# A change to a kernel

A Trainium2 kernel in Tile for eight cores. Each change is traced through the code before it is run; then its result is given, and at the end why.

## The inputs

From the reference program:

~~~python
kernel_name = 'mk_cond_resid_d2_seqx_r4_d364fd'
~~~

The reference program's inputs, by name, type and shape, before any split over the cores:

~~~text
x: bfloat16 [32, 256, 256]
cond_1024: bfloat16 [32, 256]
L0_cond_router_w: bfloat16 [8, 256]
L0_cond_router_t_w: bfloat16 [8, 256]
L0_cond_router_bias: bfloat16 [8]
L0_cond_sw1: bfloat16 [512, 256]
L0_cond_sw3: bfloat16 [512, 256]
L0_cond_sw2: bfloat16 [256, 512]
L0_cond_rw1: bfloat16 [8, 128, 256]
L0_cond_rw2: bfloat16 [8, 256, 128]
L1_cond_Wx: bfloat16 [256, 256]
L1_cond_Wh: bfloat16 [256, 256]
L1_cond_b: bfloat16 [256]
~~~

## The kernel

This version passes the check below.

~~~python
from concourse import mybir
import concourse.bass as bass
from concourse.libnrt import PhysicalAddress
from concourse.masks import make_identity
from concourse.replica_groups import get_dma_mask_from_physical
BF = mybir.dt.bfloat16
F32 = mybir.dt.float32
U32 = mybir.dt.uint32
ACT = mybir.ActivationFunctionType
OP = mybir.AluOpType
AX = mybir.AxisListType
ET = mybir.EngineType
NB, T, C, E = 4, 256, 256, 8
S, L, W = 8, 32, 10
BS = NB * S
NG = L // 4
TOL = 2.0**-7
CHUNKS = [(22, 2), (24, 4), (28, 4), (0, 4), (4, 4), (8, 4), (12, 4), (16, 4), (20, 2)]
NCH = len(CHUNKS)
RUNS = [(c, False) for c in CHUNKS[:3]] + [(c, True) for c in CHUNKS[3:]] + [(c, True) for c in [(22, 2), (24, 4), (28, 2), (30, 1), (31, 1)]]
NR = len(RUNS)
UNITS = [(0, 4), (4, 4), (8, 4), (12, 4), (16, 4), (20, 4), (24, 2), (26, 2), (28, 2), (30, 1), (31, 1)]
NU = len(UNITS)
GORD = [5, 6, 7, 0, 1, 2, 3, 4]
def input_shard_spec():
    r = ("core_a", "core_b", "hbm")
    return {"x": (r, None, None), "cond_1024": (r, None)}
def mask(src, dst):
    return get_dma_mask_from_physical(src.phys, dst.phys)
def kernel(tc, ins, outs):
    nc = tc.nc
    x, cond = ins["x"], ins["cond_1024"]
    out = outs[0]
    with (
        tc.sbuf_pool(name="const", bufs=1) as cp,
        tc.sbuf_pool(name="work", bufs=2) as wp,
        tc.tile_pool(name="dram", bufs=1, space=bass.MemoryType.DRAM) as dp,
    ):
        pid = nc.sync.partition_id()
        xT = cp.tile([128, 2, NB, T], BF, name="xT")
        w1T = cp.tile([128, 2, 512], BF, name="w1T")
        w3T = cp.tile([128, 2, 512], BF, name="w3T")
        r1T = [cp.tile([128, 2, 512], BF, name=f"r1T{q}") for q in range(2)]
        w2T = cp.tile([128, 4, 256], BF, name="w2T")
        r2T = cp.tile([128, 1, 2048], BF, name="r2T")
        r1 = ins["L0_cond_rw1"].rearrange("e h d -> (e h) d")
        nc.sync.dma_start_transpose(out=xT[:].rearrange("p k b t -> p k (b t)"), in_=x.rearrange("b t d -> (b t) d"))
        for q in range(2):
            nc.sync.dma_start_transpose(out=r1T[q][:], in_=r1[q * 512 : (q + 1) * 512, :])
        nc.sync.dma_start_transpose(out=w1T[:], in_=ins["L0_cond_sw1"][:, :])
        nc.sync.dma_start_transpose(out=w3T[:], in_=ins["L0_cond_sw3"][:, :])
        nc.sync.dma_start_transpose(out=w2T[:], in_=ins["L0_cond_sw2"][:, :])
        nc.sync.dma_start_transpose(out=r2T[:], in_=ins["L0_cond_rw2"].rearrange("e d h -> (e d) h"))
        rw = cp.tile([128, 256], BF, name="rw")
        rwT = cp.tile([128, 2, 32], BF, name="rwT")
        rbB = cp.tile([128, E], BF, name="rbB")
        wh = cp.tile([128, 2, 256], BF, name="wh")
        wx = cp.tile([128, 2, 256], BF, name="wx")
        bm = cp.tile([128, 256], BF, name="bm")
        every = cp.tile([128, NG, 8, 256], BF, name="every")
        mine = cp.tile([128, NG, 256], BF, name="mine")
        ones = cp.tile([128, 2 * BS], BF, name="ones")
        warm = cp.tile([128, 512], BF, name="warm")
        flags = cp.tile([128, 8, 1], F32, name="flags")
        gsb = cp.tile([128, 128], BF, name="gsb")
        ident = cp.tile([128, 128], BF, name="ident")
        iota = cp.tile([128, E], F32, name="iota")
        nc.vector.memset(rw[:], 0.0)
        nc.vector.memset(warm[:], 0.5)
        nc.vector.memset(bm[:], 0.0)
        nc.vector.memset(ones[:], 1.0)
        nc.vector.memset(gsb[:], 0.0)
        nc.scalar.dma_start(out=rw[0:8, :], in_=ins["L0_cond_router_w"][:, :])
        nc.scalar.dma_start(out=rw[8:16, :], in_=ins["L0_cond_router_t_w"][:, :])
        nc.scalar.dma_start(out=rw[16:20, :], in_=cond[:, :])
        nc.scalar.dma_start(out=bm[0:1, :], in_=ins["L1_cond_b"][:].unsqueeze(0))
        make_identity(nc, ident[:])
        nc.scalar.dma_start(out=rbB[:], in_=ins["L0_cond_router_bias"][:].unsqueeze(0).broadcast_to([128, E]))
        nc.scalar.preload_act_table_set("gelu_and_others")
        nc.sync.dma_start(out=wx[:], in_=ins["L1_cond_Wx"].rearrange("(k p) m -> p k m", p=128))
        nc.sync.dma_start(out=wh[:], in_=ins["L1_cond_Wh"].rearrange("(k p) m -> p k m", p=128))
        for e in range(E):
            nc.vector.memset(iota[:, e : e + 1], float(e))
        xv = xT[:].rearrange("p k b (s j) -> p k j (b s)", j=L)
        xc = cp.tile([128, 2, L, BS], BF, name="xc")
        x1 = cp.tile([128, 2, L, BS], BF, name="x1")
        hist = cp.tile([128, 2, L, BS], BF, name="hist")
        hm0 = cp.tile([128, 2, NB, S + 1], BF, name="hm0")
        condB = cp.tile([128, 2, 4, NB, S], BF, name="condB")
        gT = cp.tile([128, NG, E, 128], BF, name="gT")
        gd = dp.tile([NG * E, 128], BF, name="gd")
        def cols(t, k, j0, nj):
            return t[:, k, j0 : j0 + nj, :].rearrange("p j q -> p (j q)")
        with (
            tc.psum_pool(name="lps", bufs=4) as lp,
            tc.psum_pool(name="yps", bufs=1) as yp,
            tc.psum_pool(name="ops", bufs=1) as op_,
            tc.psum_pool(name="hps", bufs=1) as hp,
            tc.sbuf_pool(name="deep", bufs=NCH) as dpp,
        ):
            with tc.collective(replica_groups=[list(range(8))], shared_outs=[every[:], flags[:]], sems=NU + 1) as cc:
                cc.wait_entry_barrier(synchronizes=[])
                with tc.manual_schedule(engines={ET.PE, ET.Activation, ET.DVE}):
                    st = {}
                    def l0p():
                        return lp.tile([128, 512], F32, name="l0p", tag="l0p")
                    wm = l0p()
                    def heat(n):
                        for _ in range(n):
                            nc.tensor.matmul(wm[:], warm[:, 0:128], warm[:], start=True, stop=True)
                    heat(7)
                    def xcopy(n):
                        sl = slice(GORD[n] * 4, GORD[n] * 4 + 4)
                        (nc.scalar.copy if n % 2 else nc.vector.tensor_copy)(out=xc[:, :, sl, :], in_=xv[:, :, sl, :])
                    wps = op_.tile([128, 512], BF, name="op")[:, 0:64].rearrange("p (k n) -> p k n", k=2)
                    for k in range(2):
                        nc.tensor.transpose(wps[:, k, :], rw[:, k * 128 : (k + 1) * 128], ident[:, 0:32])
                    heat(2)
                    for n in range(8):
                        xcopy(n)
                    nc.vector.tensor_copy(out=rwT[:], in_=wps)
                    condT = rwT[:, :, 16:20]
                    for k in range(2):
                        nc.vector.tensor_copy(out=condB[:, k], in_=condT[:, k].unsqueeze(1).unsqueeze(3).broadcast_to([128, 4, NB, S]))
                    nc.vector.tensor_copy(out=hm0[:, :, :, 0], in_=condT)
                    def first(c, key, wT, post):
                        j0, nj = CHUNKS[c]
                        n = nj * BS
                        fs = []
                        for m in range(4):
                            for k in range(2):
                                def f(m=m, k=k):
                                    if m == 0 and k == 0:
                                        st[c, key] = l0p()
                                    nc.tensor.matmul(st[c, key][:, m * n : (m + 1) * n], wT[:, k, m * 128 : (m + 1) * 128], cols(xc, k, j0, nj), start=(k == 0), stop=(k == 1))
                                    if m == 3 and k == 1:
                                        post(st[c, key][:, 0 : 4 * n], n)
                                fs.append(f)
                        return fs
                    def fA(c):
                        def post(p, n):
                            tha = wp.tile([128, 512], BF, name="tha")[:, 0 : 4 * n]
                            nc.scalar.activation(tha, p, ACT.Tanh, scale=0.5)
                            u = wp.tile([128, 512], BF, name="u")[:, 0 : 4 * n]
                            nc.vector.scalar_tensor_tensor(u, tha, 1.0, p, OP.add, OP.mult)
                            st[c, "u"] = u
                        return first(c, "A", w1T, post)
                    def fG(c):
                        def post(p, n):
                            v = dpp.tile([128, 512], BF, name="v")[:, 0 : 4 * n]
                            nc.vector.scalar_tensor_tensor(v, st[c, "u"], 1.0 / 6.0, p, OP.mult, OP.mult)
                            st[c, "v"] = v
                        return first(c, "G", w3T, post)
                    def fR(c, q):
                        def post(p, n):
                            ge = dpp.tile([128, 512], BF, name=f"ge{q}")[:, 0 : 4 * n]
                            nc.scalar.activation(ge, p, ACT.Gelu)
                            st[c, "ge", q] = ge
                        return first(c, f"R{q}", r1T[q], post)
                    for f in fR(0, 0) + fR(1, 0):
                        f()
                    lg = yp.tile([128, 2, 128], F32, name="y")[:, 0, 0 : NG * E].rearrange("p (c e) -> p c e", e=E)
                    for k in range(2):
                        nc.tensor.matmul(lg, condB[:, k].rearrange("p j b s -> p (j b s)"), rwT[:, k, 8:16].unsqueeze(1).broadcast_to([128, NG, E]), start=(k == 0), stop=False, skip_group_check=True)
                    for g in GORD:
                        for k in range(2):
                            nc.tensor.matmul(lg[:, g, :], cols(xc, k, g * 4, 4), rwT[:, k, 0:8], start=False, stop=(k == 1), skip_group_check=True)
                    th = cp.tile([128, NG, E], F32, name="rth")
                    nc.scalar.activation(th[:], lg, ACT.Tanh, scale=0.5)
                    s = cp.tile([128, NG, E], F32, name="rs")
                    sel = cp.tile([128, NG, E], F32, name="rsel")
                    mx = cp.tile([128, NG, 8], F32, name="rmx")
                    ix = cp.tile([128, NG, 8], U32, name="rix")
                    fx = cp.tile([128, NG, 2], F32, name="rfx")
                    mk = cp.tile([128, NG, E], F32, name="rmk")
                    mk2 = cp.tile([128, NG, E], F32, name="rmk2")
                    ms = cp.tile([128, NG, E], F32, name="rms")
                    dn = cp.tile([128, NG], F32, name="rdn")
                    cz = cp.tile([128, NG], F32, name="rcz")
                    rc = cp.tile([128, NG], F32, name="rrc")
                    hf = cp.tile([128, NG], F32, name="rhf")
                    gt = cp.tile([128, NG, E], BF, name="rgt")
                    iob = iota[:].unsqueeze(1).broadcast_to([128, NG, E])
                    def seg0():
                        nc.vector.tensor_scalar(s[:], th[:], 0.5, 0.5, OP.mult, OP.add)
                        nc.vector.tensor_tensor(sel[:], s[:], rbB[:].unsqueeze(1).broadcast_to([128, NG, E]), OP.add)
                        for g in range(NG):
                            nc.vector.max(mx[:, g, :], sel[:, g, :])
                    def seg1():
                        for g in range(NG):
                            nc.vector.max_index(ix[:, g, :], mx[:, g, :], sel[:, g, :])
                        nc.vector.tensor_copy(out=fx[:], in_=ix[:, :, 0:2])
                    def seg2():
                        nc.vector.tensor_tensor(mk[:], iob, fx[:, :, 0:1].broadcast_to([128, NG, E]), OP.is_equal)
                        nc.vector.tensor_tensor(mk2[:], iob, fx[:, :, 1:2].broadcast_to([128, NG, E]), OP.is_equal)
                        nc.vector.tensor_tensor(mk[:], mk[:], mk2[:], OP.add)
                        nc.vector.tensor_tensor(ms[:], mk[:], s[:], OP.mult)
                        nc.vector.tensor_reduce(dn[:], ms[:], axis=AX.X, op=OP.add)
                    def seg3():
                        nc.vector.tensor_scalar(cz[:], dn[:], 1e-9, None, OP.is_gt)
                        nc.vector.tensor_scalar(rc[:], dn[:], 1e-9, None, OP.add)
                        nc.vector.reciprocal(rc[:], rc[:])
                        nc.vector.scalar_tensor_tensor(rc[:], rc[:], 1.0 / 3.0, cz[:], OP.mult, OP.mult)
                        nc.vector.tensor_scalar(hf[:], cz[:], -1.0 / 6.0, 1.0 / 6.0, OP.mult, OP.add)
                    def seg4():
                        nc.vector.tensor_tensor(ms[:], ms[:], rc[:].unsqueeze(2).broadcast_to([128, NG, E]), OP.mult)
                        nc.vector.tensor_tensor(mk[:], mk[:], hf[:].unsqueeze(2).broadcast_to([128, NG, E]), OP.mult)
                        nc.vector.tensor_tensor(gt[:], ms[:], mk[:], OP.add)
                    def route():
                        gps = op_.tile([128, 512], BF, name="op")[0:64, 0:128]
                        nc.tensor.transpose(gps, gt[:].rearrange("p c e -> p (c e)"), ident[:])
                        nc.vector.tensor_copy(out=gsb[0:64, :], in_=gps)
                        nc.sync.dma_start(out=gd[:], in_=gsb[0:64, :])
                        for g in GORD[2:] + [5]:
                            nc.sync.dma_start(out=gT[:, g], in_=gd[g * E : (g + 1) * E, :].rearrange("e t -> (e t)").unsqueeze(0).broadcast_to([128, E * 128]))
                    def bcast(c):
                        j0, nj = CHUNKS[c]
                        n = nj * BS
                        g, lo = j0 // 4, (j0 % 4) * BS
                        fs = []
                        for q in range(2):
                            for e in range(4):
                                def f(q=q, e=e):
                                    if e == 0:
                                        st[c, "bc", q] = l0p()
                                    i = g * E + q * 4 + e
                                    nc.tensor.matmul(st[c, "bc", q][:, e * n : (e + 1) * n], ident[:, i : i + 1].broadcast_to([128, 128]), gsb[:, lo : lo + n], start=True, stop=True)
                                fs.append(f)
                        return fs
                    def evac(c):
                        j0, nj = CHUNKS[c]
                        n = nj * BS
                        g, lo = j0 // 4, (j0 % 4) * BS
                        for q in range(2):
                            nc.scalar.copy(out=gT[:, g, q * 4 : q * 4 + 4, lo : lo + n], in_=st.pop((c, "bc", q))[:, 0 : 4 * n].rearrange("p (e t) -> p e t", e=4))
                    def gate(c):
                        j0, nj = CHUNKS[c]
                        n = nj * BS
                        g, lo = j0 // 4, (j0 % 4) * BS
                        for q in range(2):
                            hg = wp.tile([128, 512], BF, name=f"hg{q}")[:, 0 : 4 * n]
                            if (c, "bc", q) in st:
                                nc.vector.tensor_tensor(hg, st[c, "ge", q], st[c, "bc", q][:, 0 : 4 * n], OP.mult)
                            else:
                                nc.vector.tensor_tensor(hg.rearrange("p (e t) -> p e t", e=4), st[c, "ge", q].rearrange("p (e t) -> p e t", e=4), gT[:, g, q * 4 : q * 4 + 4, lo : lo + n], OP.mult)
                            st[c, "hg", q] = hg
                    def sY(c):
                        j0, nj = CHUNKS[c]
                        n = nj * BS
                        fs = []
                        parts = (0, 1, 2) if c < NCH - 1 else (1, 2, 0)
                        for part in parts:
                            for m in range(2):
                                for k in range(4):
                                    def f(part=part, m=m, k=k):
                                        if part == parts[0] and m == 0 and k == 0:
                                            st[c, "y"] = yp.tile([128, 2, 128], F32, name="y") if c < NCH - 1 else l0p()[:, 0:256].rearrange("p (m n) -> p m n", m=2)
                                        y = st[c, "y"]
                                        lo = m * 128
                                        if part == 0:
                                            lhsT, rhs = w2T[:, k, lo : lo + 128], st[c, "v"][:, k * n : (k + 1) * n]
                                        else:
                                            e = (part - 1) * 4 + k
                                            lhsT, rhs = r2T[:, 0, e * 256 + lo : e * 256 + lo + 128], st[c, "hg", part - 1][:, k * n : (k + 1) * n]
                                        nc.tensor.matmul(y[:, m, 0:n], lhsT, rhs, start=(part == parts[0] and m == 0 and k == 0), stop=(part == parts[2] and k == 3), skip_group_check=True)
                                        if part == parts[2] and m == 1 and k == 3:
                                            sl = slice(j0, j0 + nj)
                                            nc.vector.tensor_tensor(x1[:, :, sl, :], y[:, :, 0:n].rearrange("p m (j q) -> p m j q", j=nj), xc[:, :, sl, :], OP.add)
                                    fs.append(f)
                        return fs
                    bank = {}
                    def xw(r, par):
                        j0, nj = RUNS[r][0]
                        ns = len(range(par, nj, 2))
                        p = hp.tile([128, 2, 2, BS], F32, name=f"h{par}", tag=f"h{par}")
                        bank[r, par] = p
                        for m in range(2):
                            ms_ = slice(m * 128, (m + 1) * 128)
                            nc.tensor.matmul(p[:, 0:ns, m, :], bm[:, ms_], ones[:, 0 : ns * BS], start=(m == 0), stop=False, skip_group_check=True)
                            for k in range(2):
                                nc.tensor.matmul(p[:, 0:ns, m, :], wx[:, k, ms_], x1[:, k, j0 + par : j0 + nj : 2, :], start=False, stop=False, skip_group_check=True)
                    prev = [None]
                    def step(r, jj):
                        (j0, nj), main = RUNS[r]
                        j = j0 + jj
                        if jj < 2:
                            xw(r, jj)
                        p = bank[r, jj % 2]
                        if prev[0] is not None:
                            for k in range(2):
                                for m in range(2):
                                    nc.tensor.matmul(p[:, jj // 2, m, :], wh[:, k, m * 128 : (m + 1) * 128], prev[0][:, k], start=False, stop=(k == 1), skip_group_check=True)
                        src = p[:, jj // 2]
                        if main:
                            dst = nxt = hist[:, :, j, :]
                        elif j == L - 1:
                            dst, nxt = hm0[:, :, :, 1 : S + 1], hm0[:, :, :, 0:S]
                            src = src.rearrange("p m (b s) -> p m b s", s=S)
                        else:
                            dst = nxt = wp.tile([128, 2, BS], BF, name="hw")[:]
                        nc.scalar.activation(dst, src, ACT.Tanh)
                        prev[0] = nxt
                    def place(u):
                        j0, nj = UNITS[u]
                        b = j0 // 4
                        lo = (j0 - b * 4) * BS
                        return b, slice(lo, lo + nj * BS)
                    def early_out(u):
                        b, ps = place(u)
                        xh = wp.tile([128, 2, 128], BF, name="xh")
                        sl = slice(b * 4, b * 4 + 4)
                        nc.vector.tensor_tensor(xh[:], x1[:, :, sl, :].rearrange("p m j q -> p m (j q)"), hist[:, :, sl, :].rearrange("p m j q -> p m (j q)"), OP.add)
                        def fin():
                            p = op_.tile([128, 256], F32, name="op")
                            for m in range(2):
                                nc.tensor.matmul(p[:, m * 128 : (m + 1) * 128], xh[:, m], ident[:], start=(m == 0), stop=True, skip_group_check=True)
                            nc.vector.tensor_copy(out=mine[:, b, :], in_=p[:])
                        return fin
                    def late_x1(b):
                        st["o", b] = l0p()[:, 0:256]
                        for m in range(2):
                            nc.tensor.matmul(st["o", b][:, m * 128 : (m + 1) * 128], cols(x1, m, b * 4, 4), ident[:], start=(m == 0), stop=False, skip_group_check=True)
                        if b == NG - 1:
                            st["last"] = l0p()[:, 0:128]
                            nc.tensor.matmul(st["last"][96:128], x1[:, 1, L - 1, :], ident[:], start=True, stop=False, skip_group_check=True)
                    def late_out(u):
                        j0, nj = UNITS[u]
                        b, ps = place(u)
                        for m in range(2):
                            p = st["last"] if u == NU - 1 and m else st["o", b][:, m * 128 : (m + 1) * 128]
                            nc.tensor.matmul(p[ps], cols(hist, m, j0, nj), ident[:], start=False, stop=True, skip_group_check=True)
                        if u < NU - 1:
                            nc.vector.tensor_copy(out=mine[ps, b, :], in_=st["o", b][ps])
                        else:
                            nc.vector.tensor_copy(out=mine[ps, b, 0:128], in_=st["o", b][ps, 0:128])
                            nc.scalar.copy(out=mine[ps, b, 128:256], in_=st["last"][ps])
                    def R(c):
                        return fR(c, 0) + fR(c, 1)
                    pro = [seg0, seg1] + fR(2, 0) + fR(0, 1) + fR(1, 1) + fR(2, 1)
                    pro += fA(0) + [seg2] + fG(0) + R(3) + [seg3, seg4] + R(4) + R(5) + [route] + R(6) + bcast(0) + [lambda: gate(0)]
                    pro += bcast(1) + [lambda: evac(1)] + fA(1) + sY(0) + fG(1) + R(7)
                    for f in pro:
                        f()
                    extra = [fA(c) + fG(c) for c in range(2, NCH - 1)] + [R(NCH - 1), fA(NCH - 1) + fG(NCH - 1)]
                    emitted = 0
                    pend = None
                    for r in range(NR):
                        (j0, nj), main = RUNS[r]
                        items = []
                        if r + 1 < NCH:
                            gate(r + 1)
                            items = extra[r] + sY(r + 1)
                        for jj in range(nj):
                            k = -(-len(items) // (nj - jj))
                            for f in items[:k]:
                                f()
                            items = items[k:]
                            step(r, jj)
                            j = j0 + jj
                            if pend:
                                pend()
                                pend = None
                            if main and emitted < NU and j - 1 >= UNITS[emitted][0] + UNITS[emitted][1] - 1:
                                if UNITS[emitted][0] < 24:
                                    pend = early_out(emitted)
                                else:
                                    late_out(emitted)
                                emitted += 1
                            if main and j in (20, 21):
                                late_x1(j - 14)
                    late_out(NU - 1)
                    assert emitted == NU - 1
                    hb = hist[:, :, L - 1, :].rearrange("p m (b s) -> p m b s", s=S)[:, :, :, 0 : S - 1]
                    dif = cp.tile([128, 2, NB, S - 1], F32, name="dif")
                    okc = cp.tile([128, 1], F32, name="okc")
                    nc.vector.tensor_tensor(dif[:], hb, hm0[:, :, :, 1:S], OP.subtract)
                    nc.vector.tensor_tensor(dif[:], dif[:], dif[:], OP.mult)
                    nc.vector.tensor_scalar(dif[:], dif[:], TOL * TOL, None, OP.is_le)
                    nc.vector.tensor_reduce(okc[:], dif[:].rearrange("p m b s -> p (m b s)"), axis=AX.X, op=OP.min)
                for arm in tc.SwitchCoreId(engines=[ET.Pool], n=128):
                    base = arm.logical - arm.logical % 8
                    rank = arm.logical % 8
                    pas = [None] * 8
                    for k in range(8):
                        cand = PhysicalAddress(arm.pa.node_id, arm.pa.rid, k)
                        pas[cand.to_logical() - base] = cand
                    for u in range(NU):
                        b, ps = place(u)
                        cc.remote_dma(every[ps, b, rank, :], mine[ps, b, :], remote_sem=cc.sems[u], pid=pas[0].pnc, routing_id=pas[0].rid, dma_engine_mask=mask(arm.pa, pas[0]))
                    if rank == 0:
                        n = sum(mask(pas[r], pas[0]).bit_count() for r in range(8))
                        for u in range(NU):
                            b, ps = place(u)
                            cc.wait_inc(cc.sems[u], n, acquire=[every[ps, b]])
                cc.remote_dma_broadcast_einops(flags[:], okc[:], remote_sem=cc.sems[NU], repeat="R p f -> S p R f")
                cc.wait_inc(cc.sems[NU], 16, acquire=[flags[:]])
            ov = out.rearrange("(r b) (s j) d -> j (b s) r d", r=8, j=L)
            def store():
                with tc.If(pid == 0):
                    for u, (j0, nj) in enumerate(UNITS):
                        for jj in range(nj):
                            nc.sync.dma_start(out=ov[j0 + jj], in_=every[(j0 + jj) % 4 * BS : (j0 + jj) % 4 * BS + BS, j0 // 4])
            store()
            okm = cp.tile([128, 1], F32, name="okm")
            okb = cp.tile([128, 1], BF, name="okb")
            bad = cp.tile([1, 1], mybir.dt.int32, name="bad")
            nc.vector.tensor_reduce(okm[:], flags[:].rearrange("p r f -> p (r f)"), axis=AX.X, op=OP.min)
            nc.vector.tensor_copy(out=okb[:], in_=okm[:])
            tot = yp.tile([128, 2, 128], F32, name="y")
            nc.tensor.matmul(tot[0:1, 0, 0:1], okb[:], ones[:, 0:1], start=True, stop=True)
            nc.vector.tensor_scalar(bad[:], tot[0:1, 0, 0:1], 127.5, None, OP.is_lt)
            redo = nc.values_load(bad[0:1, 0:1], min_val=0, max_val=1)
            with tc.If(redo > 0):
                xs = cp.tile([128, 2, T, NB], BF, name="xs")
                hs = cp.tile([128, 2, T, NB], BF, name="hs")
                hc = cp.tile([128, 2, NB], BF, name="hc")
                for m in range(2):
                    nc.vector.tensor_copy(out=xs[:, m].rearrange("p (s j) b -> p s j b", s=S), in_=x1[:, m].rearrange("p j (b s) -> p s j b", s=S))
                nc.vector.tensor_copy(out=hc[:], in_=hm0[:, :, :, 0])
                with tc.For_i(0, T, 8) as t0:
                    for tt in range(8):
                        t = t0 + tt
                        p = hp.tile([128, 2, 2, BS], F32, name=f"h{tt % 2}", tag=f"h{tt % 2}")[:, 0, :, 0:NB]
                        for m in range(2):
                            ms_ = slice(m * 128, (m + 1) * 128)
                            nc.tensor.matmul(p[:, m, :], bm[:, ms_], ones[:, 0:NB], start=(m == 0), stop=False, skip_group_check=True)
                            for k in range(2):
                                nc.tensor.matmul(p[:, m, :], wx[:, k, ms_], xs[:, k, bass.ds(t, 1), :].rearrange("p o b -> p (o b)"), start=False, stop=False, skip_group_check=True)
                            for k in range(2):
                                nc.tensor.matmul(p[:, m, :], wh[:, k, ms_], hc[:, k], start=False, stop=(k == 1), skip_group_check=True)
                        nc.scalar.activation(hc[:], p, ACT.Tanh)
                        nc.vector.tensor_copy(out=hs[:, :, bass.ds(t, 1), :].rearrange("p m o b -> p m (o b)"), in_=hc[:])
                for m in range(2):
                    nc.vector.tensor_copy(out=hist[:, m].rearrange("p j (b s) -> p s j b", s=S), in_=hs[:, m].rearrange("p (s j) b -> p s j b", s=S))
                for b in range(NG):
                    p = op_.tile([128, 256], F32, name="op")
                    for m in range(2):
                        nc.tensor.matmul(p[:, m * 128 : (m + 1) * 128], cols(x1, m, b * 4, 4), ident[:], start=(m == 0), stop=False, skip_group_check=True)
                        nc.tensor.matmul(p[:, m * 128 : (m + 1) * 128], cols(hist, m, b * 4, 4), ident[:], start=False, stop=True, skip_group_check=True)
                    nc.vector.tensor_copy(out=mine[:, b, :], in_=p[:])
                with tc.collective(replica_groups=[list(range(8))], shared_outs=[every[:]], sems=1) as c2:
                    (rs2,) = c2.sems
                    tot_inc = 0
                    for b in range(NG):
                        tot_inc += c2.remote_dma_broadcast_einops(every[:, b], mine[:, b, :], remote_sem=rs2, repeat="R p f -> S p R f")
                    c2.wait_inc(rs2, tot_inc, acquire=[every[:]])
                store()
~~~

## The check

Each version is built for the chip and then run in the instruction-level simulator with its race detector on. The run must end, and the outputs must be finite and agree with the reference within bounds. A version can fail by a data race, a semaphore race, a deadlock, NaN or inf, wrong values, a read of memory that it has not written, or a refusal by the build. The simulator fills memory that was never written with NaN and refuses most reads of bytes that still belong to an earlier tile. Tile gives a tile its slot at its first write; tiles of one tag take their slots in the order in which the code first writes them, while other ready work may be reordered; a deadlock over slots is found when the kernel is built. The race detector takes semaphore waits and drains, with what follows from them, as order. Queue order serves between TensorE's matmuls and transposes, except in the row-tile case below; on another engine it does not order a compute instruction's write after an earlier compute instruction's read, whatever the distance. It also counts as data races, when nothing orders them, two engines on one PSUM bank and 32-partition quadrant, reads included; two matmuls from different row tiles of one tiling mode into one bank and quadrant; and two Pool instructions in which different Q7 cores both read or both write the same 16 partitions, the cores being counted from each operand's start partition. A wait on an engine's compute instruction covers its earlier compute instructions. Most reads of SBUF or PSUM bytes last written under another tensor's name are refused, padding included.

## Change 1, to the kernel above

~~~diff
--- before.py
+++ after.py
@@ -248,7 +248,7 @@
                         j0, nj = CHUNKS[c]
                         n = nj * BS
                         fs = []
-                        parts = (0, 1, 2) if c < NCH - 1 else (1, 2, 0)
+                        parts = (1, 2, 0) if c in (0, NCH - 1) else (0, 1, 2)
                         for part in parts:
                             for m in range(2):
                                 for k in range(4):
@@ -316,28 +316,27 @@
                                 nc.tensor.matmul(p[:, m * 128 : (m + 1) * 128], xh[:, m], ident[:], start=(m == 0), stop=True, skip_group_check=True)
                             nc.vector.tensor_copy(out=mine[:, b, :], in_=p[:])
                         return fin
-                    def late_x1(b):
-                        st["o", b] = l0p()[:, 0:256]
-                        for m in range(2):
-                            nc.tensor.matmul(st["o", b][:, m * 128 : (m + 1) * 128], cols(x1, m, b * 4, 4), ident[:], start=(m == 0), stop=False, skip_group_check=True)
-                        if b == NG - 1:
-                            st["last"] = l0p()[:, 0:128]
-                            nc.tensor.matmul(st["last"][96:128], x1[:, 1, L - 1, :], ident[:], start=True, stop=False, skip_group_check=True)
+                    LATE = [(24, 4, 0, 2), (28, 2, 0, 2), (30, 1, 0, 2), (31, 1, 0, 1), (31, 1, 1, 2)]
+                    def late_x1(i):
+                        j0, nj, m0, m1 = LATE[i]
+                        lo = j0 % 4 * BS
+                        p = st["o", i] = l0p()[:, 0:256] if i < 4 else yp.tile([128, 2, 128], F32, name="y").rearrange("p m n -> p (m n)")
+                        for m in range(m0, m1):
+                            nc.tensor.matmul(p[lo : lo + nj * BS, m * 128 : (m + 1) * 128], cols(x1, m, j0, nj), ident[:], start=(m == m0), stop=False, skip_group_check=True)
                     def late_out(u):
                         j0, nj = UNITS[u]
                         b, ps = place(u)
-                        for m in range(2):
-                            p = st["last"] if u == NU - 1 and m else st["o", b][:, m * 128 : (m + 1) * 128]
-                            nc.tensor.matmul(p[ps], cols(hist, m, j0, nj), ident[:], start=False, stop=True, skip_group_check=True)
-                        if u < NU - 1:
-                            nc.vector.tensor_copy(out=mine[ps, b, :], in_=st["o", b][ps])
-                        else:
-                            nc.vector.tensor_copy(out=mine[ps, b, 0:128], in_=st["o", b][ps, 0:128])
-                            nc.scalar.copy(out=mine[ps, b, 128:256], in_=st["last"][ps])
+                        for i, (lj, ln, m0, m1) in enumerate(LATE):
+                            if lj <= j0 < lj + ln:
+                                p = st["o", i]
+                                for m in range(m0, m1):
+                                    nc.tensor.matmul(p[ps, m * 128 : (m + 1) * 128], cols(hist, m, j0, nj), ident[:], start=False, stop=True, skip_group_check=True)
+                                cs = slice(m0 * 128, m1 * 128)
+                                (nc.vector.tensor_copy if m0 == 0 else nc.scalar.copy)(out=mine[ps, b, cs], in_=p[ps, cs])
                     def R(c):
                         return fR(c, 0) + fR(c, 1)
-                    pro = [seg0, seg1] + fR(2, 0) + fR(0, 1) + fR(1, 1) + fR(2, 1)
-                    pro += fA(0) + [seg2] + fG(0) + R(3) + [seg3, seg4] + R(4) + R(5) + [route] + R(6) + bcast(0) + [lambda: gate(0)]
+                    pro = [seg0, seg1, seg2, seg3, seg4] + fR(2, 0) + fR(0, 1) + fR(1, 1) + fR(2, 1)
+                    pro += R(3) + R(4) + R(5) + [route] + R(6) + bcast(0) + [lambda: gate(0)] + fA(0) + fG(0)
                     pro += bcast(1) + [lambda: evac(1)] + fA(1) + sY(0) + fG(1) + R(7)
                     for f in pro:
                         f()
@@ -357,17 +356,17 @@
                             items = items[k:]
                             step(r, jj)
                             j = j0 + jj
-                            if pend:
-                                pend()
+                            if pend and pend[0] <= j:
+                                pend[1]()
                                 pend = None
                             if main and emitted < NU and j - 1 >= UNITS[emitted][0] + UNITS[emitted][1] - 1:
                                 if UNITS[emitted][0] < 24:
-                                    pend = early_out(emitted)
+                                    pend = (j + 2, early_out(emitted))
                                 else:
                                     late_out(emitted)
                                 emitted += 1
-                            if main and j in (20, 21):
-                                late_x1(j - 14)
+                            if main and 20 <= j < 25:
+                                late_x1(j - 20)
                     late_out(NU - 1)
                     assert emitted == NU - 1
                     hb = hist[:, :, L - 1, :].rearrange("p m (b s) -> p m b s", s=S)[:, :, :, 0 : S - 1]
~~~

### Trace

1. Hunks in order.
 - `sY`: `parts` for c=0 becomes (1,2,0). Touches the `y` bank (tag `y`, bufs=1).
 - `late_x1`/`late_out`: rewritten around `LATE`, five accumulators: four of tag `l0p` (bufs=4) and one of tag `y`. Writes `mine`.
 - `pro`: `seg2`, `seg3`, `seg4` move up next to `seg1`; `fA(0)+fG(0)` move after `gate(0)`. Touches the `l0p` rotation and tags `tha`, `u`, `v`, `hg`.
 - Loop: `pend` becomes a pair (due j, fin); `late_x1` runs at j=20..24. Touches `op`, `xh` and the accumulators.

2. `sY(0)` with parts (1,2,0). Does the group still start once and stop last? `start=(part == parts[0] and m == 0 and k == 0)` fires at part 1, m=0, k=0, clearing the bits of the bank. Columns of m=1 then find clear bits and overwrite, as the Trainium skill's PSUM page states for a matmul without `first_mm`. The add into `x1` fires at `part == parts[2] and m == 1 and k == 3`, i.e. part 0, the 24th matmul. Chunk 0 still takes the `yp` branch because c < NCH-1. For c in 1..7 the order is (0,1,2) and for c=8 it is (1,2,0), both as before.

3. Operands of `sY(0)`: part 1 reads `st[0,"hg",0]`, part 2 `st[0,"hg",1]`, part 0 `st[0,"v"]`. The new list runs `bcast(0)`, `gate(0)`, `fA(0)`, `fG(0)`, `bcast(1)`, `evac(1)`, `fA(1)`, `sY(0)`. All three keys exist before `sY(0)`. `fG(0)`'s post reads `st[0,"u"]`, set by `fA(0)`'s post just before. Only one later `u` (chunk 1) is written before the loop, and `u` has two slots.

4. Moved segs. `seg2` reads `fx` from `seg1` and `s` from `seg0`; `seg3` reads `dn`; `seg4` reads `ms`, `rc`, `mk`, `hf`. Their order 0,1,2,3,4 is kept, and `th` is written on ScalarE before `pro` begins. `route` follows `seg4`, so `gt` is ready. Dependent VectorE neighbours get their waits from Tile's tracking of each access.

5. Can the prologue lock up over `l0p`? Tile order there, from R3 on, is R3, R4, R5, R6 (two each), bc0 q0, bc0 q1, A0, G0, bc1 q0, bc1 q1, A1, G1, R7.
 - bc0 q0/q1 reuse the R5 slots, freed by gelus on ScalarE; A0/G0 can take the R6 slots, likewise.
 - bc1 q0/q1 can take the bc0 slots, freed by `gate(0)` on VectorE. VectorE reaches `gate(0)` after `seg4` and the `gsb` copy in `route`; those need only TensorE's transpose, which is earlier in its queue.
 - A1 can take A0's slot, freed by tanh and the `u` op, which come after `gate(0)` on VectorE.
 - G1 can take G0's slot, freed by the `v` op; R7 can take the bc1 slots, freed by `evac(1)`, which ScalarE reaches after A0's tanh.
 Every wait points to something emitted earlier on each queue, so no cycle.

6. `gate(0)` operands: `ge` in SBUF and `bc` in PSUM, one PSUM tensor, allowed. `ge0`, `ge1` and `v` have NCH=9 slots each and nine chunks, so the changed write order holds nothing up.

7. `pend`, run by hand. In main runs unit 0 ends at j=3, so at j=4 `pend=(6, fin)`; at j=5 the test 6<=5 fails; at j=6 it runs. Unit 1: set at j=8, run at 10. Unit 5 (20,4): j=24, since j-1=23, due 26. At j=26 `pend` runs before `late_out(6)`. No `pend` is overwritten while pending. Then `late_out(7)` at 28, `late_out(8)` at 30, `late_out(9)` at 31; emitted=10=NU-1, so the assert holds, and `late_out(10)` follows. `xh` has two slots and one is live at a time; `op` has one slot, used by one `fin` at a time.

8. Are four `l0p` slots free at j=20..23? RUNS index 8 is (20,2). Items exist only for r+1<9, so the last, `extra[7]+sY(8)`, are all emitted at r=7, j=16..19, including chunk 8's `y` in `l0p`, read by the VectorE add. After j=19 no other `l0p` is made. The four new tiles fill four slots exactly and stay live until their `late_out`; no fifth is asked for because i=4 goes to `yp`.

9. Is the `y` bank free at j=24? Its last user is `sY(7)`, emitted at r=6 (j=12..15), whose reader is the `x1` add. The next is `tot`, after the collective, which waits for the ScalarE copy of `late_out(10)`. Bank total is unchanged: 4+1+1+2=8.

10. Geometry of `LATE`. i=0: lo=0, rows 0..128, M=128. i=1: (28,2), rows 0..64. i=2: (30,1), 30%4*32=64, rows 64..96. i=3 and i=4: 31%4*32=96, rows 96..128, columns 0..128 and 128..256. `cols(x1, m, j0, nj)` yields nj*32 columns, matching. All `x1` columns for 24..31 come from chunks 1 and 2, emitted by r=1.

11. Accumulation bits. Each i starts with `start=(m == m0)` in its own bank, so no group clears another. For i=4 m runs only 1, and m0=1 makes it the start. `late_out` then adds with start=False in rows covered by the start: unit 6 rows 0..64 and unit 7 rows 64..128 of i=0; unit 8 in i=1; unit 9 in i=2; unit 10 in both i=3 and i=4. `lj <= j0 < lj + ln` selects precisely those.

12. Bank conflict as a question: unit 7's matmul writes the bank VectorE read for unit 6. Quadrants 2,3 against 0,1, besides Tile's same-bank serialization. For unit 10, VectorE reads i=3's bank and ScalarE reads the `y` bank, which differ. All contractions use 128 rows, so no row-tile pair arises.

13. Reads of unwritten bytes: the copies take `p[ps, cs]`, all 256 columns for i<3, columns 0..128 for i=3 and 128..256 for i=4; all were started and added. `mine[ps, b]` is filled completely for unit 10 by two copies before its remote DMA, with waits from Tile on both.

14. Build form: `yp.tile([128, 2, 128], ...).rearrange("p m n -> p (m n)")` is called on the tile without `[:]`; elsewhere in the kernel tiles are sliced first. Rearrange on a tensor is an ordinary form, but no printed line decides it for a tile object. The (m n) merge is contiguous, 256 fp32 = 1 KiB, within a bank.

15. Weighing: no order, slot, bit or coverage fault was found. The riskiest new access is the fifth accumulator in the `y` slot at j=24; it closes because `sY(NCH-1)` takes `l0p()` and `sY(7)` ends by r=6. The remaining doubt is step 14's call form. The forecast is a pass.

Verdict before the run: it passes the check (chance of passing: 83 in 100).

### Result

The version passed the check.

## Why change 1 passed

A near version deadlocked:

~~~text
concourse.bass_interp.DeadlockException: Deadlock detected!
Tile op_1382 (needed by I-1383, InstMatmult from kernel.py::316) is waiting for a slot of tag 'op' (without tag= or offset=, a tile's tag is its name) of pool 'ops' (bufs=1); all of that tag's slots are held by op_1363.
If the tiles on a line above must be live at the same time, raise bufs= for their tag or give some of them another tag.
Core 0, ins I-1384, InstMatmult from kernel.py::316 deadlocked waiting for instruction I-1383, InstMatmult from kernel.py::316 to start in instruction I-1384
[cut]
~~~

From that version to this one:

~~~diff
--- before.py
+++ after.py
@@ -321,5 +321,5 @@
                         j0, nj, m0, m1 = LATE[i]
                         lo = j0 % 4 * BS
-                        p = st["o", i] = l0p()[:, 0:256] if i < 4 else op_.tile([128, 256], F32, name="op")
+                        p = st["o", i] = l0p()[:, 0:256] if i < 4 else yp.tile([128, 2, 128], F32, name="y").rearrange("p m n -> p (m n)")
                         for m in range(m0, m1):
                             nc.tensor.matmul(p[lo : lo + nj * BS, m * 128 : (m + 1) * 128], cols(x1, m, j0, nj), ident[:], start=(m == m0), stop=False, skip_group_check=True)
~~~

The place that could most easily have broken is the fifth accumulator, `LATE[4]`. It is created by `late_x1(4)` at j=24 and must live until `late_out(10)`, after j=31. The tag `l0p` has four slots, all taken by i=0..3, so the fifth needs a one-slot tag with no other user in that span.

Tag `y` is such a tag. Its last earlier user is `sY(7)`, emitted at j=13..15, because `sY(NCH-1)` takes `l0p()`. Its next user is `tot`, after the collective.

The near version took the slot from `op`. At j=24 the loop sets `pend = (j + 2, early_out(emitted))` for unit 5 just before `late_x1(4)`. At j=26 its `fin` asks for `op` again. The message shows this: `op_1382`, for a matmul of kernel.py::316, waits while `op_1363` holds the only slot. `op_1363` is evidently the fifth accumulator, though the message does not name its creator.

Under `manual_schedule`, the matmul that completes the accumulator stands behind that waiting matmul on TensorE, so the slot never frees.

The deciding rule comes from the code and the message: a tile held across later requests for its tag needs a slot of its own where, as under `manual_schedule` here, the work that completes it stands behind those requests on its engine. The line that prevents the deadlock is `yp.tile([128, 2, 128], F32, name="y")`.

The trace in hindsight. The forecast was right. Steps 8 and 9 decided it: four `l0p` slots for i=0..3, and a `y` slot idle from `sY(7)` until `tot`. Step 7 supplies the other half, since it places the `fin` of unit 5 at j=26, inside the life of the accumulator made at j=24; it did not draw out that this is why `op` could not hold that accumulator.

The recount agrees: 24 matmuls in `sY(0)`, 4+1+1+2=8 banks, emitted=10 before the last `late_out`.

Step 14 left open whether `rearrange` may be called on the tile without `[:]`; the pass settles that the builder accepts it. Step 12 holds in the simulator; a chip run was not run.

To carry over. When a change keeps a PSUM accumulator open across loop trips, list every later request for its tag until its last read, including deferred ones such as `pend`, and check that the tag's `bufs` leaves a slot for each.
